# A change to a kernel

A Trainium2 kernel in raw Bass. Each change is traced through the code before it is run; then its result is given, and at the end why.

## The inputs

The reference program's inputs, by name, type and shape:

~~~text
x: float32 [12500, 128]
src: int32 [200000]
dst: int32 [200000]
edge_weight: float32 [200000]
L0_gnn_W: float32 [1, 128]
L1_gnn_W_n: float32 [4, 128, 64]
L1_gnn_a_src: float32 [4, 64]
L1_gnn_a_dst: float32 [4, 64]
L1_gnn_mlp_W1: float32 [256, 256]
L1_gnn_mlp_b1: float32 [256]
L1_gnn_mlp_W2: float32 [256, 128]
L1_gnn_mlp_b2: float32 [128]
L2_gnn_W: float32 [128, 128]
L2_gnn_b: float32 [128]
L3_gnn_We1: float32 [257, 128]
L3_gnn_be1: float32 [128]
L3_gnn_We2: float32 [128, 128]
L3_gnn_be2: float32 [128]
L3_gnn_Wu1: float32 [256, 128]
L3_gnn_bu1: float32 [128]
L3_gnn_Wu2: float32 [128, 128]
L3_gnn_bu2: float32 [128]
L3_gnn_gamma: float32 [128]
L3_gnn_beta: float32 [128]
~~~

## The kernel

This version passes the check below. Parts that the changes do not touch are left out, as marked.

~~~python
from contextlib import ExitStack
import concourse.bass as bass
from concourse import mybir
F32 = mybir.dt.float32
BF16 = mybir.dt.bfloat16
I32 = mybir.dt.int32
U8 = mybir.dt.uint8
ALU = mybir.AluOpType
ACT = mybir.ActivationFunctionType
AX = mybir.AxisListType
P = 128
N = 12500
F = 128
E = 200000
H = 4
DH = 64
NT = -(-N // P)
NP = NT * P
NLAST = N - (NT - 1) * P
NB = 16
EB = NB * P
B = -(-E // EB)
ELAST = E - (B - 1) * EB
PAD_NODE = NP - 1
RANKS = NP + 4 * P
TILES = -(-E // P)
GR = -(-TILES // 4)
SIZE = [min(4, TILES - 4 * g) for g in range(GR)]
QB, BASE, REL = 64, 32, 0
DRANKS = NP + 2 * P
BIG = 1.0e30
SEED = 1597463007.0
RING = 8
APART = 6
FETCHED = ([], [NB * b + NB - 1 for b in range(6, 96, APART)])
DEEP = 3
# ... lines 37 to 40 left out
def one_hot(eng, out, iota, index, weight=None):
# ... lines 42 to 44 left out
def prog(nc, a, out, stop=99, debug=False):
    kind = "ExternalOutput" if debug else "Internal"
    def dram(name, shape, dt):
        return nc.dram_tensor(name, shape, dt, kind=kind).ap()
# ... lines 49 to 57 left out
    t2_d = dram("t2_d", (NP, F), F32)
# ... lines 59 to 64 left out
    with ExitStack() as top:
        def sb(name, shape, dt=F32, ctx=top):
            return ctx.enter_context(nc.sbuf_tensor(name, shape, dt))
        iota = sb("iota", [P, P])
        iotap = sb("iotap", [P, 1])
        ident = sb("ident", [P, P])
        ones = sb("ones", [P, P])
        eps = sb("eps", [P, 1])
        gout, dinv, dn = sb("gout", [P, NT], I32), sb("dinv", [P, NT]), sb("dn", [P, NT, 2])
        idx = sb("idx", [P, B, NB])
        lr = sb("lr", [P, B, NB], BF16)
        regs = sb("regs", [P, B * NB], I32)
        s_far = [top.enter_context(nc.semaphore(f"s_far{i}")) for i in range(DEEP)]
# ... lines 78 to 85 left out
        s_g = [top.enter_context(nc.semaphore(f"s_ring{i}")) for i in range(RING)]
        s_in = [top.enter_context(nc.semaphore(f"s_in{i}")) for i in range(3)]
        consts = dict(s_g=s_g, landed=[0] * RING, s_in=s_in, come=[0] * 3, s_far=s_far, far=[0] * DEEP, iota=iota, iotap=iotap, ident=ident, ones=ones, eps=eps,
                      idx=idx, lr=lr, regs=regs, lrf=lrf, hi=hi, lo=lo, wb=wb, num=num)
        d = dict(pen=pen_d, rowpen=rowpen_d, lrrow=lrrow_d, wcol=wcol_d, x=t0_d[:, 0:F],
                 deg=deg_d, lrn=lrn_d, far=far_d, t1=t1_d, t2=t2_d, t3=t3_d, xp=xp_d, bd=bd_d)
        with ExitStack() as ctx:
            acc = sb("acc0", [P, 1, RANKS], F32, ctx)
            with nc.psum_tensor("hist", [NT, P], F32) as hist:
                with ExitStack() as ring:
                    rows = sb("rows0", [P, 32, 4, W0], F32, ring)
                    tables = dict(wcol=wcol_d, pen=pen_d, rowpen=rowpen_d, lrrow=lrrow_d, base=base_d, rel=rel_d, qbase=qbase_d,
                                  t0=t0_d, bd=bd_d, xp=xp_d)
                    prepare(nc, sb, acc, rows, wn, vs, consts, a, tables)
                    if stop <= 0:
                        return
                    for i, n in enumerate((16, 16, 16, 16, 8)):
                        consts["landed"][i] += 16 * n
                    edge_soft(nc, sb, 1, t0_d, acc, hist, dict(consts, rows=rows, src=a["src"]), d)
                    for i, n in enumerate((32, 32, 20, 20, 19)):
                        consts["landed"][i + 3] += 16 * n
                    for k in range(len(FETCHED0)):
                        consts["far"][k % DEEP] += 16 * P
                if debug:
                    dump(nc, acc[:, :, :].rearrange("p a r -> p (a r)"), dram("acc0_d", (P, RANKS), F32))
                if stop <= 1:
                    return
                node0(nc, sb, acc, wn, vs, consts, a, d)
        first.close()
        if stop <= 2:
            return
        big = sb("big", [P, 2, RANKS])
        edge_soft(nc, sb, H, t1_d, big, None, dict(consts, dn=dn, dinv=dinv, gout=gout), d)
        if debug:
            dump(nc, big[:, :, :].rearrange("p a r -> p (a r)"), dram("acc1_d", (P, 2 * RANKS), F32))
        if stop <= 3:
            return
        node1(nc, sb, big, dn, dinv, gout, consts, a, d)
        w = {n: sb(f"w_{n}", shape, dt) for n, shape, dt in (
            ("we", [P, 2, F], F32), ("be", [P, F], F32), ("bet", [P, F], F32), ("wu", [P, 2, F], F32), ("wu2", [P, F], F32),
# ... lines 126 to 133 stand in the diff
        node3(nc, sb, big, gout, w, consts, a, d, out)
def prepare(nc, sb, acc, rows, wn, vs, c, a, d):
    ident, iota, iotap, ones, idx, lr, regs, lrf, hi, lo, wb = (
        c[n] for n in ("ident", "iota", "iotap", "ones", "idx", "lr", "regs", "lrf", "hi", "lo", "wb"))
    full, QT = (B - 1) * EB, NB // 4
    CT, NC = 14, 7
    assert NT == CT * NC and 4 * GX + 4 * CT <= 4 * 32
    flat = rows[:, :, :, :].rearrange("p g t f -> p (g t) f")
    with ExitStack() as ctx:
        def s(name, shape, dt=F32):
            return sb(name, shape, dt, ctx)
        def sem(name):
            return ctx.enter_context(nc.semaphore(name))
        scratch = [acc[0:B, 0, k * EB:(k + 1) * EB] for k in range(6)]
        srci, srcf, dsti, dstf, wrow, hif = scratch
        hii, cum, start, rel = srci, srci, dsti, dstf
        srci, hii, dsti = srci.bitcast(I32), hii.bitcast(I32), dsti.bitcast(I32)
        xw = acc[:, 0, EB:2 * EB].rearrange("p (t f) -> p t f", f=F)
        lof = s("lof", [B, EB])
        ii, ip = s("ii", [P, P], I32), s("ip", [P, 1], I32)
        tri = s("tri", [P, P])
        prevl, nextf = s("prevl", [B, 1], I32), s("nextf", [B, 1], I32)
        pl = s("pl", [B, 2])
        pen = s("pen", [B, NB, P + 1])
        rowpen = s("rowpen", [B, 2, NB])
        bf, off = s("bf", [B, NB]), s("off", [B, 1])
# ... lines 160 to 171 left out
        s_iota, s_made, s_idx, s_off, s_tp, s_ev = (sem(n) for n in ("s_iota", "s_made", "s_idx", "s_off", "s_tp", "s_ev"))
        s_src, s_dst, s_w = c["s_in"]
        s_st, s_rb, s_sc, s_wn = (sem(n) for n in ("s_st", "s_rb", "s_sc", "s_wn"))
        PAD, CONST, SRCF, HL, CUM, REST, BASES = range(1, 8)
        s_x, s_xo = [sem(f"s_x{i}") for i in range(4)], [sem(f"s_xo{i}") for i in range(2)]
        block = ctx.enter_context(nc.Block(no_gpsimd_drain=True))
# ... lines 178 to 193 left out
        def _(e):
            e.iota(ii[:, :], [[1, P]], base=0, channel_multiplier=0).then_inc(s_iota, 1)
            e.iota(ip[:, :], [[1, 1]], base=0, channel_multiplier=1).then_inc(s_iota, 1)
            for g in range(GX):
                b16, q = divmod(g, QT)
                e.wait_ge(s_idx, q + 1)
                for j in range(4):
                    t = 4 * q + j
                    e.indirect_dma_start(rows[:, g, j, 0:F], None, a["x"],
                                         bass.IndirectOffsetOnAxis(ap=idx[:, b16, t:t + 1].bitcast(I32), axis=0)
                                         ).then_inc(c["s_g"][g // 4], 16)
        @block.sync
        def _(e):
# ... lines 207 to 212 left out
            e.dma_start(prevl[1:B - 1, :], x[0:full - EB].rearrange("(b e) -> b e", e=EB)[:, EB - 1:EB],
                        allow_slow_non_contiguous=True).then_inc(s_dst, 16)
            e.dma_start(prevl[B - 1:B, :], x[full - 1:full].rearrange("(b e) -> b e", b=1)).then_inc(s_dst, 16)
            e.dma_start(nextf[0:B - 2, :], x[EB:full].rearrange("(b e) -> b e", e=EB)[:, 0:1],
                        allow_slow_non_contiguous=True).then_inc(s_dst, 16)
# ... lines 218 to 392 left out
def dump(nc, src, dst):
    with nc.semaphore("s_dump" + dst.tensor.name) as s, nc.Block() as block:
# ... lines 395 to 398 left out
def load_values(nc, engine, ap, most):
    _, v = nc.values_load_multi_w_load_instructions(ap, engines=(engine,), min_val=0, max_val=most,
                                                    skip_runtime_bounds_check_because="no rank is above NP")
    return v
def edge_light(nc, sb, mode, table, acc, c, d):
    mlp = mode == "mlp"
    NR, NS, ND, NW = RING, 4, 4, 2
    PE, DVE, SP = mybir.EngineType.PE, mybir.EngineType.DVE, mybir.EngineType.SP
    NQ = NB // 4
    with ExitStack() as ctx:
        def s(name, shape, dt=F32):
            return sb(f"{name}_{mode}", shape, dt, ctx)
        def ps(name, shape):
            return ctx.enter_context(nc.psum_tensor(f"{name}_{mode}", shape, F32))
        def sem(name):
            return ctx.enter_context(nc.semaphore(f"{name}_{mode}"))
        rows = s("rows", [P, NR, 4, F])
        idx, lr, regs = c["idx"], c["lr"], c["regs"]
        lanes = ([], FETCHED[1] if mlp else [])
        lane = {t: (q, k) for q, tiles in enumerate(lanes) for k, t in enumerate(tiles)}
        S = s("S", [P, NS, 4, P])
        zb = s("zb", [P, 512], BF16)
        iop = ps("iop", [P, 3, P])
        pn = [ps(f"pn{i}", [P, 512]) for i in range(2)]
# ... lines 423 to 439 left out
            pw = ps("pw", [P, 4, P])
            s_w, s_dd, s_p, s_pv = sem("s_w"), sem("s_dd"), sem("s_p"), sem("s_pv")
            many = [len(tiles) for tiles in FETCHED]
            fcol, fidx = s("fcol", [P, sum(many)]), s("fidx", [sum(many), P], I32)
            px = ps("px", [P, P])
            s_fx = sem("s_fx")
        flist = c["flist"]
        frow = [s(f"frow{q}", [P, DEEP, F]) for q in range(2)]
        s_far, before = [c["s_in"], c["s_far"]], [list(c["come"]), list(c["far"])]
        s_g, landed = c["s_g"], list(c["landed"])
        s_init, s_S, s_mm, s_add = sem("s_init"), sem("s_S"), sem("s_mm"), sem("s_add")
# ... lines 451 to 459 left out
        def gathered(g):
            return s_g[g % NR], landed[g % NR] + 16 * sum(near(k) for k in range(g % NR, g + 1, NR))
# ... lines 462 to 588 left out
            e.tensor_copy(iop[:, 0, :], c["iota"][:, :])
# ... lines 590 to 592 left out
                e.tensor_copy(iop[:, 2, :], c["bet"][:, :])
# ... lines 594 to 622 left out
                e.tensor_copy(wt["V"][:, :], pw[:, 1, :])
                e.tensor_copy(v9[:, :], pw[0:9, 2, :])
                e.drain().then_inc(s_pv, 1)
                def parts(x, out, n):
                    for i in range(3):
                        e.tensor_copy(out[:, i, :], x)
                        e.drain()
                        if i < 2:
                            e.tensor_tensor(x, x, out[:, i, :], ALU.subtract)
                            e.drain()
                def choose(out, p, m, n):
                    e.tensor_scalar(out, p[:, 0, :], mask[0:n, m:m + 1], None, ALU.mult)
                    for i in (1, 2):
                        e.drain()
                        e.scalar_tensor_tensor(out, p[:, i, :], mask[0:n, m + i:m + i + 1], out, ALU.mult, ALU.add)
                    e.drain()
# ... lines 639 to 642 left out
                e.tensor_copy(wt["v9"][:, :], v9r[:, :])
# ... lines 644 to 648 left out
                    e.tensor_copy(wt["b3"][:, j, :], v9r[0:3, :])
                e.wait_ge(s_p, 3)
                e.tensor_tensor(wt["bu1"][:, :], buc[:, :], pw[:, 0, 0:1], ALU.subtract)
# ... lines 652 to 661 left out
            def hot(g):
                b, q = divmod(g, NQ)
                if g >= NS:
                    e.wait_ge(s_mm, g - NS + 1)
                n = SIZE[g]
                e.tensor_tensor(S[:, g % NS, 0:n, :], iop[:, 0, :].unsqueeze(1).broadcast_to([P, n, P]),
                                lr[:, b, 4 * q:4 * q + n].unsqueeze(2).broadcast_to([P, n, P]),
                                ALU.is_equal).then_inc(s_S, 1)
# ... lines 670 to 685 left out
            def add(g, r0):
                e.drain()
                e.wait_ge(s_mm, g + 1)
                w = acc[:, 1, bass.ds(r0, 4 * P)]
                e.tensor_tensor(w, w, pn[g % 2][:, :], ALU.add).then_inc(s_add, 1)
# ... lines 691 to 734 left out
    NR, NS, LB = 2 * GB, 2 if gat else 4, 8
    AHEAD = NR - 2
    STEPS, ROOT, LEAN = 6, 28, 1 if gat else 0
    count = [TB if gat else min(4 * n, TILES - 4 * f) for f, n in zip(first, sizes)]
    fetched = [min(4 * n, TILES - 4 * f) for f, n in zip(first, sizes)]
    PE, DVE, SP = mybir.EngineType.PE, mybir.EngineType.DVE, mybir.EngineType.SP
    ident, ones, idx, lr, regs = c["ident"], c["ones"], c["idx"], c["lr"] if heads > 1 else c["lrf"], c["regs"]
    with ExitStack() as ctx:
        def s(name, shape, dt=F32):
            return sb(f"{name}_h{heads}", shape, dt, ctx)
        def ps(name, shape):
            return ctx.enter_context(nc.psum_tensor(f"{name}_h{heads}", shape, F32))
        def sem(name):
            return ctx.enter_context(nc.semaphore(f"{name}_h{heads}"))
        rows = s("rows", [P, NR, 4, width]) if gat else c["rows"]
        early = 0 if gat else GX
        lane = {} if gat else {t: k for k, t in enumerate(FETCHED0)}
        S = s("S", [P, NS, 4, P])
        zb = s("zb", [P, 512], BF16)
# ... lines 754 to 757 left out
        col = s("col", [P, 1])
# ... lines 759 to 775 left out
        pn = [ps(f"pn{i}", [P, blocks, 512]) for i in range(2)]
        iop = ps("iop", [P, P + 1])
# ... lines 778 to 805 left out
        s_init, s_chain, s_S, s_sca, s_mm, s_add = (sem(n) for n in ("s_init", "s_chain", "s_S", "s_sca", "s_mm", "s_add"))
# ... lines 807 to 955 left out
            def turn(b, after, out, x):
                e.wait_ge(s_chain, at(b, after))
                n = x.shape[0]
                e.transpose(out, x, ident[0:n, 0:n]).then_inc(s_chain, 1)
# ... lines 960 to 1013 left out
            def place(g, j, r0):
                last_tile = j == SIZE[g] - 1
                for k in range(blocks):
                    last = e.matmul(pn[g % 2][:, k, bass.ds(r0, P)], rows[:, g % NR, j, k * P:(k + 1) * P],
                                    S[:, g % NS, j, :], start=False, stop=last_tile)
                if last_tile:
                    last.then_inc(s_mm, 1)
# ... lines 1021 to 1063 left out
            e.tensor_copy(iop[:, 0:P], c["iota"][:, :])
            e.tensor_copy(iop[:, P:P + 1], c["iotap"][:, 0:1])
# ... lines 1066 to 1215 left out
            def hot(g):
                if g >= NS:
                    e.wait_ge(s_mm, g - NS + 1)
                n = SIZE[g]
                b16, t = divmod(4 * g, NB)
                e.tensor_tensor(S[:, g % NS, 0:n, :], iop[:, 0:P].unsqueeze(1).broadcast_to([P, n, P]),
                                lr[:, b16, t:t + n].unsqueeze(2).broadcast_to([P, n, P]),
                                ALU.is_equal).then_inc(s_S, 1)
# ... lines 1224 to 1234 left out
                e.tensor_scalar(ntri[:, :], c["iota"][0:NT, :], c["iotap"][0:NT, 0:1], None, ALU.is_gt)
                e.tensor_scalar(node[:, :], c["iotap"][0:NT, 0:1].broadcast_to([NT, P]), float(P), None, ALU.mult)
# ... lines 1237 to 1240 left out
                e.tensor_tensor(node[:, :], node[:, :], c["iota"][0:NT, :], ALU.add)
# ... lines 1242 to 1335 left out
UNITS = -(-NT // 4)
def unit(u):
    return 4 * u, min(4, NT - 4 * u)
# ... lines 1339 to 1343 left out
        last = e.bn_aggr(mv[:, j, :], st[:, j, :])
    return last
def scalars(e, dev, mv, rs, nm):
    e.reciprocal(rs, dev)
    e.drain()
    return e.scalar_tensor_tensor(nm, mv, -1.0, rs, ALU.mult, ALU.mult)
def node0(nc, sb, acc, wn, vs, c, a, d):
    ACTE = mybir.EngineType.Activation
    ident = c["ident"]
    with ExitStack() as ctx:
        def s(name, shape, dt=F32):
            return sb(f"n0_{name}", shape, dt, ctx)
        def ps(name, shape):
            return ctx.enter_context(nc.psum_tensor(f"n0_{name}", shape, F32))
        def sem(name):
            return ctx.enter_context(nc.semaphore(f"n0_{name}"))
        U4, NX = [P, 4, F], 5
# ... lines 1361 to 1363 left out
        lr = [s(f"lr{i}", [P, 4 * P], BF16) for i in range(3)]
        Es, Ar, y = [s(f"Es{i}", U4) for i in range(2)], [s(f"Ar{i}", U4) for i in range(2)], [s(f"y{i}", U4) for i in range(2)]
        xT, win = [s(f"xT{i}", U4) for i in range(2)], [s(f"win{i}", U4) for i in range(2)]
# ... lines 1367 to 1369 left out
        st, mv = s("st", [P, 4, 6]), [s(f"mv{i}", [P, 4, 2]) for i in range(2)]
        dev, rs, nm = ([s(f"{x}{i}", [P, 4, 1]) for i in range(2)] for x in ("dev", "rs", "nm"))
        pa, pe, pt = ps("pa", U4), ps("pe", U4), ps("pt", U4)
# ... lines 1373 to 1376 left out
        s_win, s_A, s_Ar, s_Es, s_E, s_y, s_dev, s_rs, s_n, s_T, s_xT, s_H, s_sd, s_tab, s_row = (
            sem(n) for n in ("s_win", "s_A", "s_Ar", "s_Es", "s_E", "s_y", "s_dev", "s_rs", "s_n", "s_T", "s_xT", "s_H", "s_sd", "s_tab", "s_row"))
# ... lines 1379 to 1435 left out
            def turn(u):
                n = unit(u)[1]
                e.wait_ge(s_n, u + 1)
                if u > 0:
                    e.wait_ge(s_xT, u)
                for j in range(n):
                    last = e.transpose(pt[:, j, :], xs[u % NX][:, j, 0:F], ident[:, :])
                last.then_inc(s_T, 1)
# ... lines 1444 to 1473 left out
            def deviate(u):
                n = unit(u)[1]
                e.wait_ge(s_y, u + 1)
                e.activation(dev[u % 2][:, 0:n, :], mv[u % 2][:, 0:n, 1:2], ACT.Sqrt, bias=c["eps"][:, 0:1]).then_inc(s_dev, 1)
# ... lines 1478 to 1486 left out
            def turned(u):
                n = unit(u)[1]
                e.wait_ge(s_T, u + 1)
                if u >= 2:
                    e.wait_ge(s_H, u - 1)
                e.copy(xT[u % 2][:, 0:n, :], pt[:, 0:n, :]).then_inc(s_xT, 1)
            def fill(u):
                n = unit(u)[1]
                e.wait_ge(s_H, u + 1)
                if u >= 2:
                    e.wait_ge(s_o[u % 2], 16 * (u // 2))
                e.copy(tab[u % 2][:, 0:n, 0:W1 - 1], ph[:, 0:n, 0:W1 - 1]).then_inc(s_tab, 1)
# ... lines 1499 to 1525 left out
            def settle(u):
                n = unit(u)[1]
                e.wait_ge(s_E, u + 1)
                if u >= 2:
                    e.wait_ge(s_n, u - 1)
                e.tensor_tensor(y[u % 2][:, 0:n, :], xi[u % 3][:, 0:n, :], pe[:, 0:n, :], ALU.add)
                e.drain()
                moments(e, y[u % 2], st, mv[u % 2], n).then_inc(s_y, 1)
            def scale(u):
                n = unit(u)[1]
                e.wait_ge(s_dev, u + 1)
                scalars(e, dev[u % 2][:, 0:n, :], mv[u % 2][:, 0:n, 0:1], rs[u % 2][:, 0:n, :], nm[u % 2][:, 0:n, :]
                        ).then_inc(s_rs, 1)
# ... lines 1539 to 1570 left out
def node1(nc, sb, big, dn, dinv, gout, c, a, d):
    ident = c["ident"]
    with ExitStack() as ctx:
        def s(name, shape, dt=F32):
            return sb(f"n1_{name}", shape, dt, ctx)
        def ps(name, shape):
            return ctx.enter_context(nc.psum_tensor(f"n1_{name}", shape, F32))
        def sem(name):
            return ctx.enter_context(nc.semaphore(f"n1_{name}"))
        U4, FL = [P, 4, F], [P, 4 * P]
# ... lines 1581 to 1586 left out
        st, mv = s("st", [P, 4, 6]), [s(f"mv{i}", [P, 4, 2]) for i in range(2)]
        dev, rs, nm = ([s(f"{x}{i}", [P, 4, 1]) for i in range(2)] for x in ("dev", "rs", "nm"))
        ph = [ps(f"ph{i}", [P, 2, 4 * P]) for i in range(2)]
        po = [ps(f"po{i}", U4) for i in range(2)]
        pt = [ps(f"pt{i}", U4) for i in range(2)]
        s_w, s_w2 = sem("s_w"), sem("s_w2")
        s_in, come = c["s_in"], list(c["come"])
        s_o = [sem(f"s_o{i}") for i in range(2)]
        s_cc, s_H, s_hid, s_O, s_y, s_dev, s_rs, s_n, s_T, s_self, s_t2 = (
# ... lines 1596 to 1624 left out
        def _(e):
# ... lines 1626 to 1648 left out
            def turn(u):
                n = unit(u)[1]
                e.wait_ge(s_t2, u + 1)
                if u >= 2:
                    e.wait_ge(s_self, u - 1)
                for j in range(n):
                    last = e.transpose(pt[u % 2][:, j, :], t2[u % 2][:, j, :], ident[:, :])
                last.then_inc(s_T, 1)
# ... lines 1657 to 1664 left out
        def _(e):
            def positive(u):
# ... lines 1667 to 1669 left out
                e.activation(cc[u % 2][:, :, 0:n * P], big[:, :, t * P:(t + n) * P], ACT.Relu).then_inc(s_cc, 1)
            def deviate(u):
                n = unit(u)[1]
                e.wait_ge(s_y, u + 1)
                e.activation(dev[u % 2][:, 0:n, :], mv[u % 2][:, 0:n, 1:2], ACT.Sqrt, bias=c["eps"][:, 0:1]).then_inc(s_dev, 1)
            def normal(u):
                t, n = unit(u)
                e.wait_ge(s_rs, u + 1)
                for j in range(n):
                    last = e.activation(big[:, 0, (t + j) * P:(t + j + 1) * P], y[u % 2][:, j, :], ACT.Identity,
                                        scale=rs[u % 2][:, j, :], bias=nm[u % 2][:, j, :])
                last.then_inc(s_n, 1)
            def hide(u):
                n = unit(u)[1] * P
                e.wait_ge(s_H, u + 1)
                if u == 0:
                    e.wait_ge(s_w, 32)
# ... lines 1687 to 1691 left out
            def begin(u):
                t, n = unit(u)
                e.wait_ge(s_T, u + 1)
                e.copy(big[:, 1, t * P:(t + n) * P].rearrange("p (t r) -> p t r", r=P), pt[u % 2][:, 0:n, :]).then_inc(s_self, 1)
# ... lines 1696 to 1708 left out
        def _(e):
            e.wait_ge(s_w2, 32)
            def settle(u):
# ... lines 1712 to 1714 left out
                if u >= 2:
                    e.wait_ge(s_n, u - 1)
# ... lines 1717 to 1721 left out
                moments(e, y[u % 2], st, mv[u % 2], n).then_inc(s_y, 1)
            def scale(u):
                n = unit(u)[1]
                e.wait_ge(s_dev, u + 1)
                scalars(e, dev[u % 2][:, 0:n, :], mv[u % 2][:, 0:n, 0:1], rs[u % 2][:, 0:n, :], nm[u % 2][:, 0:n, :]
                        ).then_inc(s_rs, 1)
            def weigh(u):
                t, n = unit(u)
                e.wait_ge(s_n, u + 1)
                if u >= 2:
                    e.wait_ge(s_T, u - 1)
                    e.wait_ge(s_o[u % 2], 16 * (u // 2))
                e.tensor_tensor(t2[u % 2][:, 0:n, :], big[:, 0, t * P:(t + n) * P].rearrange("p (t f) -> p t f", f=F),
                                dinv[:, t:t + n].unsqueeze(2).broadcast_to([P, n, F]), ALU.mult).then_inc(s_t2, 1)
            for i in range(UNITS + 2):
                if 0 <= i - 2 < UNITS:
                    scale(i - 2)
                if 0 <= i - 1 < UNITS:
                    settle(i - 1)
                if 0 <= i - 2 < UNITS:
                    weigh(i - 2)
    for i in range(3):
        c["come"][i] += 16 * len(range(i, UNITS, 3))
SIZES3 = (1, 2, 3, 3, 3, 3, 3, 3, 2, 2)
CHUNKS = [range(sum(SIZES3[:k]), sum(SIZES3[:k + 1])) for k in range(len(SIZES3))]
LEAD = 2
assert CHUNKS[-1][-1] + 1 == UNITS
def chunk(k):
# ... lines 1750 to 1872 stand in the diff
                n = unit(u)[1]
# ... lines 1874 to 1903 stand in the diff
                v = rows_of(u)
                e.wait_ge(s_zg, u + 1)
# ... lines 1906 to 1925 stand in the diff
        def s(name, shape, dt=F32):
            return sb(f"n3_{name}", shape, dt, ctx)
        def ps(name, shape):
            return ctx.enter_context(nc.psum_tensor(f"n3_{name}", shape, F32))
        def sem(name):
            return ctx.enter_context(nc.semaphore(f"n3_{name}"))
        U4 = [P, 4, F]
        dg = [s(f"dg{i}", [9, 4 * P], BF16) for i in range(3)]
        xT, uT = [s(f"xT{i}", [P, 4 * P]) for i in range(2)], [s(f"uT{i}", [P, 4 * P]) for i in range(2)]
        y, z = [s(f"y{i}", U4) for i in range(12)], [s(f"z{i}", U4) for i in range(12)]
        st = s("st", [P, 2 * NT, 6])
        rs, nm = s("rs", [P, 2 * NT, 1]), s("nm", [P, 2 * NT, 1])
        ve, bits, sq, far, mid, own = (s(x, [P, 8 * max(SIZES3), 1]) for x in ("ve", "bits", "sq", "far", "mid", "own"))
        pt, pu, po = ([ps(f"{x}{i}", [P, 4 * P]) for i in range(2)] for x in ("pt", "pu", "po"))
        s_in, come = c["s_in"], list(c["come"])
        s_o = [sem(f"s_o{i}") for i in range(4)]
        s_T, s_xT, s_U, s_uT, s_O, s_y, s_rs, s_n, s_res = (
            sem(n) for n in ("s_T", "s_xT", "s_U", "s_uT", "s_O", "s_y", "s_rs", "s_n", "s_res"))
        block = ctx.enter_context(nc.Block(no_gpsimd_drain=True))
        def sent(upto):
            i = upto % 12 // 3
            return s_o[i], 16 * sum(unit(k)[1] for k in range(upto + 1) if k % 12 // 3 == i)
        def count(k):
            t0, t1 = tiles(chunk(k))
            return t1 - t0
        def slot(k, second):
# ... lines 1952 to 1959 left out
        def load(e, u):
            t, n = unit(u)
            for k in range(3):
                e.dma_start(dg[u % 3][3 * k:3 * k + 3, 0:n * P].rearrange("k (t p) -> k t p", p=P),
                            d["deg"][t:t + n, :, :].rearrange("t k p -> k t p")).then_inc(s_in[u % 3], 16)
# ... lines 1965 to 1972 left out
        def _(e):
# ... lines 1974 to 1980 left out
            for i in range(4):
                e.wait_ge(s_o[i], 16 * sum(unit(u)[1] for u in range(UNITS) if u % 12 // 3 == i))
        @block.tensor
        def _(e):
            def turn(u):
                t, n = unit(u)
                if u >= 2:
                    e.wait_ge(s_xT, u - 1)
                for j in range(n):
                    last = e.transpose(pt[u % 2][:, j * P:(j + 1) * P], big[:, 0, (t + j) * P:(t + j + 1) * P], ident[:, :])
                last.then_inc(s_T, 1)
            def hidden(u):
# ... lines 1993 to 1999 left out
                e.wait_ge(s_xT, u + 1)
                e.matmul(pu[u % 2][:, 0:n], w["wu"][:, 0, :], xT[u % 2][:, 0:n], start=False, stop=True).then_inc(s_U, 1)
# ... lines 2002 to 2020 left out
        def _(e):
            def turned(u):
                n = unit(u)[1] * P
                e.wait_ge(s_T, u + 1)
                if u >= 2:
                    e.wait_ge(s_U, u - 1)
                e.copy(xT[u % 2][:, 0:n], pt[u % 2][:, 0:n]).then_inc(s_xT, 1)
            def bend(u):
                n = unit(u)[1] * P
                e.wait_ge(s_U, u + 1)
                if u >= 2:
                    e.wait_ge(s_O, u - 1)
                e.activation(uT[u % 2][:, 0:n], pu[u % 2][:, 0:n], ACT.Gelu, bias=w["bu1"][:, 0:1]).then_inc(s_uT, 1)
            def normal(u):
# ... lines 2035 to 2066 left out
        def _(e):
# ... lines 2068 to 2070 left out
            def settle(u):
# ... lines 2072 to 2088 left out
                e.tensor_tensor(v1, v1, w["gam"][:, :].unsqueeze(1).broadcast_to(bc), ALU.mult)
# ... lines 2090 to 2147 left out
    wt = np.ascontiguousarray(np.transpose(np.asarray(inputs["L1_gnn_W_n"]), (2, 0, 1)))
# ... lines 2149 to 2158 left out
~~~

## The check

Each version is built for the chip and then run in the instruction-level simulator with its race detector on. The run must end, and the outputs must be finite and agree with the reference within bounds. A version can fail by a data race, a semaphore race, a deadlock, NaN or inf, wrong values, a read of memory that it has not written, or a refusal by the build. The simulator fills memory that was never written with NaN and refuses most reads of bytes that still belong to an earlier tile. The race detector takes semaphore waits and drains, with what follows from them, as order. Queue order serves between TensorE's matmuls and transposes, except in the row-tile case below; on another engine it does not order a compute instruction's write after an earlier compute instruction's read, whatever the distance. It also counts as data races, when nothing orders them, two engines on one PSUM bank and 32-partition quadrant, reads included; two matmuls from different row tiles of one tiling mode into one bank and quadrant; and two Pool instructions in which different Q7 cores both read or both write the same 16 partitions, the cores being counted from each operand's start partition. A wait on an engine's compute instruction covers its earlier compute instructions. Most reads of SBUF or PSUM bytes last written under another tensor's name are refused, padding included.

## Change 1, to the kernel above

~~~diff
--- before.py
+++ after.py
@@ -126,8 +126,7 @@
             ("gam", [P, F], F32), ("V", [P, F], F32), ("wg", [P, F], F32), ("bg", [P, F], F32), ("bu1", [P, 1], F32), ("v9", [9, F], BF16), ("b3", [3, 4, F], BF16),
             ("one3", [3, P], BF16))}
         consts["flist"] = sb("flist", [33, max(map(len, FETCHED)) * P], I32)
-        edge_light(nc, sb, "sum", t2_d, big, dict(consts, dn=dn, w=w, a=a), d)
-        node2(nc, sb, big, dinv, w, consts, a, d)
+        edge_sum(nc, sb, t2_d, big, dinv, dict(consts, dn=dn, w=w, a=a), d)
         if stop <= 5:
             return
         edge_light(nc, sb, "mlp", t3_d, big, dict(consts, bet=w["bet"], crow=a["L3_gnn_We1"][2 * F:2 * F + 1, :]), dict(d, dst=bd_d))
@@ -1750,123 +1749,196 @@
     return CHUNKS[k] if 0 <= k < len(CHUNKS) else range(0)
 def tiles(units):
     return 4 * units[0] if len(units) else 0, min(NT, 4 * units[-1] + 4) if len(units) else 0
-def node2(nc, sb, big, dinv, w, c, a, d):
-    ident = c["ident"]
+LAST = GR - UNITS + 2
+RUNS = [range(k, min(k + 3, 21)) for k in range(0, 21, 3)] + [range(21, 23), range(23, UNITS)]
+RUN = {u: k for k, run in enumerate(RUNS) for u in run}
+LATE = 5
+assert 4 * GR - TILES <= 1 and UNITS == 25 and all(run[-1] + 2 < run[0] + LATE for run in RUNS)
+def settled(u):
+    return min(GR, -(-(TILES - NT + min(NT, 4 * u + 4)) // 4))
+def edge_sum(nc, sb, table, acc, dinv, c, d):
+    NR, NS = RING, 4
+    PE, DVE = mybir.EngineType.PE, mybir.EngineType.DVE
+    NQ = NB // 4
+    a, wt, ident, idx, lr, regs = c["a"], c["w"], c["ident"], c["idx"], c["lr"], c["regs"]
     with ExitStack() as ctx:
         def s(name, shape, dt=F32):
-            return sb(f"n2_{name}", shape, dt, ctx)
+            return sb(f"{name}_sum", shape, dt, ctx)
         def ps(name, shape):
-            return ctx.enter_context(nc.psum_tensor(f"n2_{name}", shape, F32))
+            return ctx.enter_context(nc.psum_tensor(f"{name}_sum", shape, F32))
         def sem(name):
-            return ctx.enter_context(nc.semaphore(f"n2_{name}"))
+            return ctx.enter_context(nc.semaphore(f"{name}_sum"))
         U4 = [P, 4, F]
+        rows, S, zb = s("rows", [P, NR, 4, F]), s("S", [P, NS, 4, P]), s("zb", [P, 512], BF16)
+        we2, we2T = s("we2", [P, F]), s("we2T", [P, F])
+        be2, be9, betc, buc = s("be2", [P, 1]), s("be9", [P, 9]), s("betc", [P, 1]), s("buc", [P, 1])
+        bu2, be3 = s("bu2", [3, F]), s("be3", [3, F])
+        v9, v9r, v9p = s("v9", [9, F]), s("v9r", [9, F]), s("v9p", [9, 3, F], BF16)
+        mask, degf, deg = s("mask", [9, 6]), s("degf", [NT, P]), s("deg", [NT, 3, P], BF16)
+        many = [len(tiles) for tiles in FETCHED]
+        fcol, fidx, flist = s("fcol", [P, sum(many)]), s("fidx", [sum(many), P], I32), c["flist"]
         z, xT, ta, tb = ([s(f"{x}{i}", U4) for i in range(2)] for x in ("z", "xT", "ta", "tb"))
         st, mv = s("st", [P, 4, 6]), s("mv", [P, NT, 2])
-        rs, nm = s("rs", [P, NT, 1]), s("nm", [P, NT, 1])
-        ve, half, bits, sq = (s(x, [P, 8, 1]) for x in ("ve", "half", "bits", "sq"))
-        pa, pt = [ps(f"pa{i}", U4) for i in range(2)], [ps(f"pt{i}", U4) for i in range(2)]
-        pg = [ps(f"pg{i}", [P, 4, 2, F]) for i in range(2)]
+        dev, rs, nm = s("dev", [P, NT, 1]), s("rs", [P, NT, 1]), s("nm", [P, NT, 1])
+        iop = ps("iop", [P, 2, P])
+        pn = [ps(f"pn{i}", [P, 512]) for i in range(2)]
+        pa, pt = [ps(f"pa{i}", U4) for i in range(2)], ps("pt", U4)
+        pg = ps("pg", [P, 4, 2, F])
+        pw, px = pa[0], iop[:, 1, :]
+        s_w, s_dd, s_p, s_pv, s_fx = sem("s_w"), sem("s_dd"), sem("s_p"), sem("s_pv"), sem("s_fx")
+        s_g, landed = c["s_g"], list(c["landed"])
+        s_init, s_S, s_mm, s_add = sem("s_init"), sem("s_S"), sem("s_mm"), sem("s_add")
         s_o = [sem(f"s_o{i}") for i in range(2)]
-        s_A, s_z, s_zg, s_y, s_rs, s_n, s_T, s_xT, s_G, s_ta, s_tb = (
-            sem(n) for n in ("s_A", "s_z", "s_zg", "s_y", "s_rs", "s_n", "s_T", "s_xT", "s_G", "s_ta", "s_tb"))
+        s_A, s_z, s_zg, s_y, s_dev, s_rs, s_n, s_T, s_xT, s_G, s_ta, s_tb = (
+            sem(n) for n in ("s_A", "s_z", "s_zg", "s_y", "s_dev", "s_rs", "s_n", "s_T", "s_xT", "s_G", "s_ta", "s_tb"))
         block = ctx.enter_context(nc.Block(no_gpsimd_drain=True))
+        turns = {u + LATE: u for u in range(UNITS)}
+        ends = {run[-1]: k for k, run in enumerate(RUNS)}
+        STEPS = UNITS + LATE + 3
+        def gathered(g):
+            return s_g[g % NR], landed[g % NR] + 16 * sum(SIZE[k] for k in range(g % NR, g + 1, NR))
         def rows_of(u):
             t, n = unit(u)
-            return big[:, 0, t * P:(t + n) * P].rearrange("p (t f) -> p t f", f=F)
+            return acc[:, 0, t * P:(t + n) * P].rearrange("p (t f) -> p t f", f=F)
+        def span(run):
+            t0, (t, n) = 4 * run[0], unit(run[-1])
+            return t0, t + n
         @block.sync
         def _(e):
+            row = lambda n, k: a[n].rearrange("(o f) -> o f", o=1).broadcast_to([k, F])
+            col = lambda n: a[n].rearrange("(p o) -> p o", o=1)
+            e.dma_start(we2[:, :], a["L3_gnn_We2"]).then_inc(s_w, 16)
+            e.dma_start(wt["wu"][:, :, :], a["L3_gnn_Wu1"].rearrange("(k p) j -> p k j", p=P)).then_inc(s_w, 16)
+            e.dma_start(wt["we"][:, :, :], a["L3_gnn_We1"][0:2 * F, :].rearrange("(k p) j -> p k j", p=P)).then_inc(s_w, 16)
+            e.dma_start(wt["wu2"][:, :], a["L3_gnn_Wu2"]).then_inc(s_w, 16)
+            e.dma_start(wt["wg"][:, :], a["L2_gnn_W"]).then_inc(s_w, 16)
+            e.dma_start(wt["bg"][:, :], row("L2_gnn_b", P)).then_inc(s_w, 16)
+            for t, n in ((be2, "L3_gnn_be2"), (betc, "L3_gnn_beta"), (buc, "L3_gnn_bu1")):
+                e.dma_start(t[:, :], col(n), allow_slow_non_contiguous=True).then_inc(s_w, 16)
+            for t, n, k in ((wt["be"], "L3_gnn_be1", P), (wt["bet"], "L3_gnn_beta", P), (wt["gam"], "L3_gnn_gamma", P),
+                            (bu2, "L3_gnn_bu2", 3), (be3, "L3_gnn_beta", 3)):
+                e.dma_start(t[:, :], row(n, k)).then_inc(s_w, 16)
+            e.wait_ge(s_fx, 3)
+            e.dma_start(d["far"], fidx[:, :]).then_inc(s_dd, 16)
+            e.wait_ge(s_dd, 16)
+            for q in range(2):
+                if many[q]:
+                    e.dma_start(flist[32 * q:32 * q + 1, 0:many[q] * P],
+                                d["far"][q * many[0]:q * many[0] + many[q], :].rearrange("t e -> (t e)").rearrange("(o x) -> o x", o=1)
+                                ).then_inc(s_dd, 16)
+            listed = 16 + 16 * sum(n > 0 for n in many)
+            e.wait_ge(s_dd, listed)
+            e.wait_ge(s_pv, 3)
+            e.dma_start(d["deg"], deg[:, :, :]).then_inc(s_dd, 16)
+            e.wait_ge(s_dd, listed + 16)
             for u in range(UNITS):
                 t, n = unit(u)
                 e.wait_ge(s_ta, u + 1)
                 e.wait_ge(s_tb, u + 1)
-                for table, tile in ((d["t3"], ta), (d["bd"], tb)):
-                    e.dma_start(table[t * P:(t + n) * P, :].rearrange("(t p) f -> p t f", p=P), tile[u % 2][:, 0:n, :]
+                for out, tile in ((d["t3"], ta), (d["bd"], tb)):
+                    e.dma_start(out[t * P:(t + n) * P, :].rearrange("(t p) f -> p t f", p=P), tile[u % 2][:, 0:n, :]
                                 ).then_inc(s_o[u % 2], 16)
             for i in range(2):
                 e.wait_ge(s_o[i], 32 * len(range(i, UNITS, 2)))
         @block.gpsimd
         def _(e):
-            def clear(u):
+            for g in range(GR):
+                if g >= NR:
+                    e.wait_ge(s_mm, g - NR + 1)
+                b, q = divmod(g, NQ)
+                for j in range(SIZE[g]):
+                    t = 4 * q + j
+                    e.indirect_dma_start(rows[:, g % NR, j, :], None, table,
+                                         bass.IndirectOffsetOnAxis(ap=idx[:, b, t:t + 1].bitcast(I32), axis=0)
+                                         ).then_inc(s_g[g % NR], 16)
+            for u in range(UNITS):
                 t, n = unit(u)
                 e.wait_ge(s_A, u + 1)
-                e.memset(big[:, 1, t * P:(t + n) * P], 0.0)
-            def inverse(k):
-                u = min(2 * k + 1, UNITS - 1)
-                t0, t1 = 8 * k, min(NT, 8 * k + 8)
-                n = t1 - t0
-                y, v, h, q = rs[:, t0:t1, :], ve[:, 0:n, :], half[:, 0:n, :], sq[:, 0:n, :]
-                e.wait_ge(s_y, u + 1)
-                e.tensor_scalar(v, mv[:, t0:t1, 1:2], 1e-5, None, ALU.add)
-                e.drain()
-                e.tensor_copy(bits[:, 0:n, :], v.bitcast(I32))
-                e.tensor_scalar(h, v, -0.5, None, ALU.mult)
-                e.drain()
-                e.tensor_scalar(y.bitcast(I32), bits[:, 0:n, :], -0.5, SEED, ALU.mult, ALU.add)
-                for _ in range(3):
-                    e.drain()
-                    e.tensor_tensor(q, y, y, ALU.mult)
-                    e.drain()
-                    e.tensor_tensor(q, q, h, ALU.mult)
-                    e.drain()
-                    e.tensor_scalar(q, q, 1.5, None, ALU.add)
-                    e.drain()
-                    e.tensor_tensor(y, y, q, ALU.mult)
-                e.drain()
-                e.tensor_tensor(q, mv[:, t0:t1, 0:1], y, ALU.mult)
-                e.drain()
-                e.tensor_scalar(nm[:, t0:t1, :], q, -1.0, None, ALU.mult)
-                e.drain().then_inc(s_rs, 1)
-            for k in range(-(-UNITS // 2)):
-                inverse(k)
-            for u in range(UNITS):
-                clear(u)
+                e.memset(acc[:, 1, t * P:(t + n) * P], 0.0)
             e.drain()
         @block.tensor
         def _(e):
+            e.wait_ge(s_init, 1)
+            e.wait_ge(s_fx, 1)
+            e.transpose(px[0:sum(many), :], fcol[:, :], ident[:, :]).then_inc(s_fx, 1)
+            e.wait_ge(s_w, 16 * 14)
+            e.transpose(pw[:, 0, :], we2[:, :], ident[:, :])
+            e.transpose(pw[0:NT, 3, :], c["dn"][:, :, 0], ident[:, :]).then_inc(s_p, 1)
+            e.wait_ge(s_pv, 1)
+            e.matmul(pw[:, 1, :], we2T[:, :], wt["wu"][:, 1, :], start=True, stop=True)
+            e.matmul(pw[0:9, 2, :], be9[:, :], wt["wu"][:, 1, :], start=True, stop=True).then_inc(s_p, 1)
+            e.wait_ge(s_pv, 2)
+            e.matmul(pw[:, 0, 0:1], wt["wu"][:, 0, :], betc[:, :], start=True, stop=True).then_inc(s_p, 1)
+            def place(g, r0):
+                if g >= 2:
+                    e.wait_ge(s_add, g - 1)
+                e.matmul(pn[g % 2][:, :], zb[:, 0:P], zb[:, :], start=True, stop=False)
+                e.wait_ge(s_S, g + 1)
+                sg, ng = gathered(g)
+                e.wait_ge(sg, ng)
+                for j in range(SIZE[g]):
+                    last = e.matmul(pn[g % 2][:, bass.ds(r0[j], P)], rows[:, g % NR, j, :], S[:, g % NS, j, :],
+                                    start=False, stop=(j == SIZE[g] - 1))
+                last.then_inc(s_mm, 1)
             def project(u):
                 t, n = unit(u)
+                e.wait_ge(s_add, settled(u))
+                if u == 0:
+                    e.wait_ge(s_pv, 4)
                 if u >= 2:
                     e.wait_ge(s_z, u - 1)
                 for j in range(n):
-                    last = e.matmul(pa[u % 2][:, j, :], big[:, 1, (t + j) * P:(t + j + 1) * P], w["wg"][:, :], start=True, stop=True)
+                    last = e.matmul(pa[u % 2][:, j, :], acc[:, 1, (t + j) * P:(t + j + 1) * P], wt["wg"][:, :], start=True, stop=True)
                 last.then_inc(s_A, 1)
             def turn(u):
                 t, n = unit(u)
                 e.wait_ge(s_n, u + 1)
-                if u >= 2:
-                    e.wait_ge(s_xT, u - 1)
+                if u >= 1:
+                    e.wait_ge(s_xT, u)
                 for j in range(n):
-                    last = e.transpose(pt[u % 2][:, j, :], big[:, 0, (t + j) * P:(t + j + 1) * P], ident[:, :])
+                    last = e.transpose(pt[:, j, :], acc[:, 0, (t + j) * P:(t + j + 1) * P], ident[:, :])
                 last.then_inc(s_T, 1)
-            def table(u):
+            def fill(u):
                 n = unit(u)[1]
                 e.wait_ge(s_xT, u + 1)
-                if u >= 2:
-                    e.wait_ge(s_ta, u - 1)
-                    e.wait_ge(s_tb, u - 1)
+                if u >= 1:
+                    e.wait_ge(s_ta, u)
+                    e.wait_ge(s_tb, u)
                 for j in range(n):
-                    last = e.matmul(pg[u % 2][:, j, :, :].rearrange("p k f -> p (k f)"), xT[u % 2][:, j, :],
-                                    w["we"][:, :, :].rearrange("p k f -> p (k f)"), start=True, stop=True)
+                    last = e.matmul(pg[:, j, :, :].rearrange("p k f -> p (k f)"), xT[u % 2][:, j, :],
+                                    wt["we"][:, :, :].rearrange("p k f -> p (k f)"), start=True, stop=True)
                 last.then_inc(s_G, 1)
-            project(0)
-            for i in range(UNITS + 5):
-                if i + 1 < UNITS:
-                    project(i + 1)
-                if 0 <= i - 5 < UNITS:
-                    table(i - 5)
-                if 0 <= i - 4 < UNITS:
-                    turn(i - 4)
+            def after(step):
+                if step < UNITS:
+                    project(step)
+                if step - 2 in turns:
+                    fill(turns[step - 2])
+                if step - 1 in turns:
+                    turn(turns[step - 1])
+            for g in range(GR):
+                b, q = divmod(g, NQ)
+                if q == 0:
+                    r0 = load_values(nc, PE, regs[REL:REL + 1, b * NB:(b + 1) * NB], 3 * P)
+                place(g, r0[4 * q:4 * q + 4])
+                if g >= LAST:
+                    after(g - LAST)
+            for step in range(GR - LAST, STEPS):
+                after(step)
         @block.scalar
         def _(e):
             def bend(u):
                 n = unit(u)[1]
                 e.wait_ge(s_z, u + 1)
                 e.activation(z[u % 2][:, 0:n, :], z[u % 2][:, 0:n, :], ACT.Gelu).then_inc(s_zg, 1)
+            def deviate(k):
+                t0, t1 = span(RUNS[k])
+                e.wait_ge(s_y, RUNS[k][-1] + 1)
+                e.activation(dev[:, t0:t1, :], mv[:, t0:t1, 1:2], ACT.Sqrt, bias=c["eps"][:, 0:1]).then_inc(s_dev, 1)
             def normal(u):
                 t, n = unit(u)
-                e.wait_ge(s_rs, u // 2 + 1)
+                e.wait_ge(s_rs, RUN[u] + 1)
                 for j in range(t, t + n):
-                    v = big[:, 0, j * P:(j + 1) * P]
+                    v = acc[:, 0, j * P:(j + 1) * P]
                     last = e.activation(v, v, ACT.Identity, scale=rs[:, j, :], bias=nm[:, j, :])
                 last.then_inc(s_n, 1)
             def turned(u):
@@ -1874,30 +1946,103 @@
                 e.wait_ge(s_T, u + 1)
                 if u >= 2:
                     e.wait_ge(s_G, u - 1)
-                e.copy(xT[u % 2][:, 0:n, :], pt[u % 2][:, 0:n, :]).then_inc(s_xT, 1)
+                e.copy(xT[u % 2][:, 0:n, :], pt[:, 0:n, :]).then_inc(s_xT, 1)
             def fill(u):
                 n = unit(u)[1]
                 e.wait_ge(s_G, u + 1)
                 if u >= 2:
                     e.wait_ge(s_o[u % 2], 32 * (u // 2))
-                e.copy(ta[u % 2][:, 0:n, :], pg[u % 2][:, 0:n, 0, :]).then_inc(s_ta, 1)
-            for i in range(UNITS + 5):
-                if 0 <= i - 5 < UNITS:
-                    turned(i - 5)
-                if 0 <= i - 4 < UNITS:
-                    normal(i - 4)
-                if i < UNITS:
-                    bend(i)
-                if 0 <= i - 5 < UNITS:
-                    fill(i - 5)
+                e.copy(ta[u % 2][:, 0:n, :], pg[:, 0:n, 0, :]).then_inc(s_ta, 1)
+            for step in range(STEPS):
+                if step - 1 in turns:
+                    turned(turns[step - 1])
+                if step in turns:
+                    normal(turns[step])
+                if step < UNITS:
+                    bend(step)
+                if step - 2 in turns:
+                    fill(turns[step - 2])
+                if step - 2 in ends:
+                    deviate(ends[step - 2])
         @block.vector
         def _(e):
+            e.tensor_copy(iop[:, 0, :], c["iota"][:, :])
+            e.memset(zb[:, :], 0.0)
+            e.drain().then_inc(s_init, 1)
+            for q in [q for q in range(2) if many[q]]:
+                f0, f1 = q * many[0], q * many[0] + many[q]
+                b0 = FETCHED[q][0] // NB
+                e.tensor_scalar(fcol[:, f0:f1], idx[:, b0:b0 + APART * (many[q] - 1) + 1:APART, NB - 1].bitcast(I32), float(F * 4), None, ALU.mult)
+            e.drain().then_inc(s_fx, 1)
+            e.wait_ge(s_fx, 2)
+            e.tensor_copy(fidx[:, :], px[0:sum(many), :])
+            e.drain().then_inc(s_fx, 1)
+            e.wait_ge(s_w, 16 * 14)
+            e.tensor_copy(be9[:, :], be2[:, :].broadcast_to([P, 9]))
+            e.wait_ge(s_p, 1)
+            e.tensor_copy(we2T[:, :], pw[:, 0, :])
+            e.tensor_copy(degf[:, :], pw[0:NT, 3, :])
+            e.drain().then_inc(s_pv, 1)
+            e.memset(wt["one3"][:, :], 1.0)
+            p9 = c["iotap"][0:9, 0:1]
+            e.tensor_scalar(mask[:, 0:1], p9, 3.0, None, ALU.is_lt)
+            e.tensor_scalar(mask[:, 2:3], p9, 6.0, None, ALU.is_ge)
+            for i in range(3):
+                e.tensor_scalar(mask[:, 3 + i:4 + i], p9, float(i), None, ALU.is_equal)
+            e.drain()
+            e.tensor_tensor(mask[:, 1:2], mask[:, 0:1], mask[:, 2:3], ALU.add)
+            e.drain()
+            e.tensor_scalar(mask[:, 1:2], mask[:, 1:2], -1.0, 1.0, ALU.mult, ALU.add)
+            e.wait_ge(s_p, 2)
+            e.tensor_copy(wt["V"][:, :], pw[:, 1, :])
+            e.tensor_copy(v9[:, :], pw[0:9, 2, :])
+            e.drain().then_inc(s_pv, 1)
+            def parts(x, out, n):
+                for i in range(3):
+                    e.tensor_copy(out[:, i, :], x)
+                    e.drain()
+                    if i < 2:
+                        e.tensor_tensor(x, x, out[:, i, :], ALU.subtract)
+                        e.drain()
+            def choose(out, p, m, n):
+                e.tensor_scalar(out, p[:, 0, :], mask[0:n, m:m + 1], None, ALU.mult)
+                for i in (1, 2):
+                    e.drain()
+                    e.scalar_tensor_tensor(out, p[:, i, :], mask[0:n, m + i:m + i + 1], out, ALU.mult, ALU.add)
+                e.drain()
+            parts(degf[:, :], deg, NT)
+            e.drain().then_inc(s_pv, 1)
+            parts(v9[:, :], v9p, 9)
+            choose(v9r[:, :], v9p, 0, 9)
+            e.tensor_copy(wt["v9"][:, :], v9r[:, :])
+            e.tensor_tensor(bu2[:, :], bu2[:, :], be3[:, :], ALU.subtract)
+            e.drain()
+            parts(bu2[:, :], v9p[0:3, :, :], 3)
+            choose(v9r[0:3, :], v9p[0:3, :, :], 3, 3)
+            for j in range(4):
+                e.tensor_copy(wt["b3"][:, j, :], v9r[0:3, :])
+            e.wait_ge(s_p, 3)
+            e.tensor_tensor(wt["bu1"][:, :], buc[:, :], pw[:, 0, 0:1], ALU.subtract)
+            e.drain().then_inc(s_pv, 1)
+            def hot(g):
+                b, q = divmod(g, NQ)
+                if g >= NS:
+                    e.wait_ge(s_mm, g - NS + 1)
+                n = SIZE[g]
+                e.tensor_tensor(S[:, g % NS, 0:n, :], iop[:, 0, :].unsqueeze(1).broadcast_to([P, n, P]),
+                                lr[:, b, 4 * q:4 * q + n].unsqueeze(2).broadcast_to([P, n, P]),
+                                ALU.is_equal).then_inc(s_S, 1)
+            def add(g, r0):
+                e.drain()
+                e.wait_ge(s_mm, g + 1)
+                w = acc[:, 1, bass.ds(r0, 4 * P)]
+                e.tensor_tensor(w, w, pn[g % 2][:, :], ALU.add).then_inc(s_add, 1)
             def message(u):
                 t, n = unit(u)
                 e.wait_ge(s_A, u + 1)
                 for j in range(n):
                     last = e.scalar_tensor_tensor(z[u % 2][:, j, :], pa[u % 2][:, j, :], dinv[:, t + j:t + j + 1],
-                                                  w["bg"][:, :], ALU.mult, ALU.add)
+                                                  wt["bg"][:, :], ALU.mult, ALU.add)
                 last.then_inc(s_z, 1)
             def settle(u):
                 t, n = unit(u)
@@ -1906,20 +2051,42 @@
                 e.tensor_tensor(v, z[u % 2][:, 0:n, :], v, ALU.add)
                 e.drain()
                 moments(e, v, st, mv[:, t:t + n, :], n).then_inc(s_y, 1)
+            def scale(k):
+                t0, t1 = span(RUNS[k])
+                e.wait_ge(s_dev, k + 1)
+                scalars(e, dev[:, t0:t1, :], mv[:, t0:t1, 0:1], rs[:, t0:t1, :], nm[:, t0:t1, :]).then_inc(s_rs, 1)
             def fill(u):
                 n = unit(u)[1]
                 e.wait_ge(s_ta, u + 1)
                 if u >= 2:
                     e.wait_ge(s_o[u % 2], 32 * (u // 2))
-                e.tensor_tensor(tb[u % 2][:, 0:n, :], pg[u % 2][:, 0:n, 1, :], w["be"][:, :].unsqueeze(1).broadcast_to([P, n, F]),
+                e.tensor_tensor(tb[u % 2][:, 0:n, :], pg[:, 0:n, 1, :], wt["be"][:, :].unsqueeze(1).broadcast_to([P, n, F]),
                                 ALU.add).then_inc(s_tb, 1)
-            for i in range(UNITS + 6):
-                if i < UNITS:
-                    message(i)
-                if 0 <= i - 1 < UNITS:
-                    settle(i - 1)
-                if 0 <= i - 6 < UNITS:
-                    fill(i - 6)
+            def after(step):
+                if step < UNITS:
+                    message(step)
+                if 0 <= step - 1 < UNITS:
+                    settle(step - 1)
+                if step - 3 in turns:
+                    fill(turns[step - 3])
+                if step - 2 in ends:
+                    scale(ends[step - 2])
+            hot(0)
+            for i in range(GR + 1):
+                if i + 1 < GR:
+                    hot(i + 1)
+                g = i - 1
+                if g >= 0:
+                    if g % 16 == 0:
+                        r0 = load_values(nc, DVE, regs[QB:QB + 1, g:min(g + 16, GR)], NP)
+                    add(g, r0[g % 16])
+                if LAST <= i < GR:
+                    after(i - LAST)
+            for step in range(GR - LAST, STEPS):
+                after(step)
+            e.drain()
+    for g in range(GR):
+        c["landed"][g % NR] += 16 * SIZE[g]
 def node3(nc, sb, big, gout, w, c, a, d, out):
     ident = c["ident"]
     with ExitStack() as ctx:
~~~

### Trace

1. The diff, hunk by hunk.
   - `prog`: `edge_light("sum")` and `node2` become one call to `edge_sum`.
   - Module level: `LAST`, `RUNS`, `RUN`, `LATE`, `settled` are added.
   - `edge_sum` merges both bodies into one Block. PSUM tensors are `iop`, `pn`, `pa`, single `pt`, single `pg`, with aliases `pw = pa[0]` and `px = iop[:, 1, :]`.
   - Sync takes the weight loads, `far`, `flist`, `deg` and the output stores.
   - Pool takes the gathers, then the memsets; its Newton inverse goes.
   - PE takes the setup, `place`, then staggered `project`/`fill`/`turn`.
   - ACT gains `deviate` per run, and `normal` waits by `RUN`.
   - DVE takes the setup, `hot`, `add`, `message`, `settle`, `scale`, `fill`. `landed` is updated at the end.

2. Space. PSUM: `iop` 1 bank, `pn` 2, `pa` 2, `pt` 1, `pg` (4 KiB) 2, so 8 banks exactly. `edge_light` allocates a 1.5 KiB `iop` before its full-bank `pn`, so bank alignment is already relied on. SBUF for `edge_sum` is about 50 KB: `rows` 16384, `S` 8192, four tile pairs 16384, the rest small. `node3` needs about 66 KB (24 tiles of 2048 B alone are 49152) above the same `big` and `w`, so this fits.

3. Constants: N=12500, NT=98, UNITS=25, TILES=1563, GR=391, last SIZE 3, LAST=368, STEPS=33. `FETCHED[1]` has 15 tiles, so `many=[0, 15]`; `idx[:, 6:91:6, 15]` gives 15 columns, as `fcol` holds. The assert holds: 4*391-1563=1, and runs of three give k+4 < k+5.

4. Does `px` collide with `iop` in one bank? DVE writes `iop`, drains and raises `s_init`. It then touches only SBUF, `idx` and `fcol`, until `e.wait_ge(s_fx, 2)`. PE transposes after `s_init` 1 and `s_fx` 1, and its completion gives 2. The first `hot` comes later in DVE's stream. A start flag clears bits, not data, as the Trainium skill's PSUM page states, so `iop[:, 0, :]` survives. The three `s_fx` increments form a chain, so no wait is ambiguous.

5. Does `pw` collide with `pa[0]`? The handshake is PE `s_p` 1, DVE `s_pv` 1, PE `s_p` 2, DVE `s_pv` 2, PE `s_p` 3. Between `s_pv` 2 and `s_p` 3 DVE works in SBUF only. Its last read, `pw[:, 0, 0:1]`, is drained into `s_pv` 4, and `project(0)` has `e.wait_ge(s_pv, 4)`. The share is ordered.

6. Setup loads: six, then three, then five make 14, matching `16 * 14`. `s_dd`: 16, then `flist` to 32 = `listed`, then `deg` to 48. `parts` and `choose` drain between dependent steps, and `v9r` is copied out before the later drains that precede its reuse.

7. Ring: gather g+8 waits `s_mm` g+1, which follows PE's wait for all of group g, so no count is filled by a later DMA. `pn` bank reuse waits `s_add` g-1; `S` reuse waits `s_mm` g-3. `r0[4q:4q+4]` gives relative offsets; DVE reloads at g%16==0 and its last slice stops at GR.

8. Does `project(u)` read columns that a later `add` still changes? `settled(0)=ceil(1469/4)=368`, `settled(22)=390`, `settled(23)=391`. After that many groups, at most (NT-4u-4)*128-64 edges remain. If every node has an edge, at least 12500 minus that, i.e. 128(4u+4)+20 ranks, are already begun, so later windows start above unit u. The rank construction itself is left out; with about 16 edges per node spread evenly, `r0` near g=368 would be around 11776 against unit 0's 0..511. Pool's memset follows `s_A`, hence the read and the same adds. `project` carries `e.wait_ge(s_add, settled(u))`.

9. Deadlock at the join. PE: `place(368)`, then `project(0)` needs `s_add` 368, i.e. `add(367)`. DVE at i=368 does `hot(369)` (`s_mm` 366) and `add(367)` (`s_mm` 368) before `message(0)`. `place(368)` needs `hot(368)`, from i=367. Step k generally needs `add(367+k)`, issued at i=368+k ahead of `message(k)`. At step 23 `add(390)` was issued at i=391, before the trailing loop.

10. Steady state at step s. PE: `project(s)`, `fill(s-7)`, `turn(s-6)`. ACT: `turned(s-6)`, `normal(s-5)`, `bend(s)`, `fill(s-7)`, then `deviate`. DVE: `message(s)`, `settle(s-1)`, `fill(s-8)`, `scale`. PE `fill(s-7)` needs `s_tb` s-7, DVE's `fill(s-8)` in the same step; before it DVE needs only `project(s)`, ahead on PE, and `bend(s-1)` from ACT's preceding step. `turn(s-6)` needs `normal(s-6)` and `turned(s-7)`, both a step earlier. `scale` waits for ACT's same-step `deviate`, whose predecessors need PE steps already enabled by DVE's `fill`. `normal(run[0])` is at step run[0]+5, after `scale` at run[-1]+2. No cycle. The last work is DVE `fill(24)` at step 32, inside STEPS.

11. Single-buffered banks. `turn(u)` waits `s_xT` u before rewriting `pt`. `fill(u)` waits `s_ta` u and `s_tb` u before rewriting `pg`. ACT and DVE both read `pg`, but DVE first waits `s_ta` u+1, so the reads do not collide.

12. DVE write after read: `message(k)` rewrites `z[k%2]`, read by `settle(k-2)`. That `settle` drains after the read, and it waited `s_zg`, so ACT is done too. `st` is separated by the same drain. After step 22 no `add` drain remains, yet the `settle` drain still stands between. `ta`/`tb` reuse waits `s_o` 32*(u//2).

13. `scale`: `dev` comes after `s_dev`, which follows `s_y`, so `mv` is complete; `scalars` drains between `rs` and `nm`. `eps` is the constant `node1` also uses. Runs cover 0..24 without gaps.

14. Handover: `c["landed"]` is the shared list, raised by 16*SIZE per slot, what the gathers add; no `s_in` or `s_far` increment is made here. Sync waits every store, and Pool ends with a drain.

15. Weighing: no fault emerged. The riskiest access is PE's early read of `acc[:, 1, ...]` during the adds, closed by `e.wait_ge(s_add, settled(u))` given the rank bound. The forecast is a pass.

Verdict before the run: it passes the check (chance of passing: 85 in 100).

### Result

The version passed the check. It also gave the right result on a Trainium2 chip.

## Why change 1 passed

A near version deadlocked:

~~~text
DeadlockException: Deadlock detected!
simulate(): machine quiescent with 6 timeline(s) still parked — deadlock:
  Core 0: ACT waits for PE, PE waits for ACT.
  Core 0: ACT is stuck at I-121935 (EventSemaphore, just before kernel.py:1950): s_T_sum (Sem223) is 20 and must be >= 22. PE I-121605 (Matmult, kernel.py:1900) would add 1, but comes 4 instructions after I-121601, where PE is stuck; 3 more instructions would add to it.
[cut]
~~~

From that version to this one:

~~~diff
--- before.py
+++ after.py
@@ -1753,9 +1753,8 @@
 RUNS = [range(k, min(k + 3, 21)) for k in range(0, 21, 3)] + [range(21, 23), range(23, UNITS)]
 RUN = {u: k for k, run in enumerate(RUNS) for u in run}
-assert 4 * GR - TILES <= 1 and UNITS == 25
+LATE = 5
+assert 4 * GR - TILES <= 1 and UNITS == 25 and all(run[-1] + 2 < run[0] + LATE for run in RUNS)
 def settled(u):
     return min(GR, -(-(TILES - NT + min(NT, 4 * u + 4)) // 4))
-def turn_step(u):
-    return RUNS[RUN[u]][-1] + 3 + u - RUNS[RUN[u]][0]
 def edge_sum(nc, sb, table, acc, dinv, c, d):
     NR, NS = RING, 4
@@ -1794,7 +1793,7 @@
             sem(n) for n in ("s_A", "s_z", "s_zg", "s_y", "s_dev", "s_rs", "s_n", "s_T", "s_xT", "s_G", "s_ta", "s_tb"))
         block = ctx.enter_context(nc.Block(no_gpsimd_drain=True))
-        turns = {turn_step(u): u for u in range(UNITS)}
+        turns = {u + LATE: u for u in range(UNITS)}
         ends = {run[-1]: k for k, run in enumerate(RUNS)}
-        STEPS = turn_step(UNITS - 1) + 4
+        STEPS = UNITS + LATE + 3
         def gathered(g):
             return s_g[g % NR], landed[g % NR] + 16 * sum(SIZE[k] for k in range(g % NR, g + 1, NR))
~~~

The fragile place is the staggered schedule, where PE, ACT and DVE look units up by step in the dictionary `turns`. All 25 units need a key of their own, because `s_n`, `s_T` and `s_xT` count units in order. `turns = {u + LATE: u for u in range(UNITS)}` gives the distinct keys 5 to 29, and the assert `run[-1] + 2 < run[0] + LATE` puts each run's `scale` ahead of its first `normal`.

The near version's `turn_step(u)` gives u+5 in a run of three but u+4 in the two runs of two. Unit 20 gets 20+3+20-18 = 25, and unit 21 gets 22+3+21-21 = 25. The later entry overwrites the first, so unit 20 has no `normal`, `turn` or `turned`.

`s_T` therefore stops at 20, for units 0 to 19. ACT stands in `turned(21)`, which needs 22, as the message says. PE's `turn(21)` would add 1, and units 22, 23 and 24 are the "3 more". The message does not name PE's wait. It is likely `e.wait_ge(s_n, u + 1)`, which needs 22 where only 21 `normal` calls can have run.

The deciding rule comes from the code: one dictionary key holds one unit, and the semaphores count every unit.

The trace in hindsight. The forecast was right. Step 10 decided it, with steps 3 and 9: the per-step indices `fill(s-7)`, `turn(s-6)`, `normal(s-5)` recount correctly from `u + LATE`, and the last DVE `fill(24)` falls at step 32 of STEPS 33. It used the one-to-one keys without stating that they are distinct, which is what the near version lost. No step that the forecast rests on proved false. Step 12's aside is off by one: `add(390)` at i=391 still drains between steps 22 and 23, but nothing depends on it.

Step 8 rested on the left-out rank construction and on nodes all having edges. The pass settles that doubt for the tested input, as it does for step 2's estimate of space.

To carry over. When a change schedules units through a dictionary keyed by a computed step, list the keys where group lengths change and check that each unit keeps its own. Semaphores that count units run one short after a dropped one, so a wait for `u + 1` then needs a later unit's increment and can deadlock.
